# Vector-engine schedule of the attention stage's block loop: order of its instructions, and how it signals the scalar, tensor and sync engines

A Trainium2 kernel in raw Bass, reviewed for correctness before it was run.

## The reference

~~~python
import numpy as np
import jax
import jax.numpy as jnp
def _softmax(x, axis=-1):
    return jax.nn.softmax(x, axis=axis)
def _gelu(x):
    return jax.nn.gelu(x, approximate=True)
def _silu(x):
    return jax.nn.silu(x)
def _sigmoid(x):
    return jax.nn.sigmoid(x)
def _layernorm(x, axis=-1, eps=1e-05):
    m = jnp.mean(x, axis=axis, keepdims=True)
    v = jnp.var(x, axis=axis, keepdims=True)
    return (x - m) / jnp.sqrt(v + eps)
def _scatter_add(tgt, idx, src, axis=0):
    return tgt.at[idx].add(src)
def _segment_sum(src, seg, n):
    return jax.ops.segment_sum(src, seg, n)
kernel_name = 'mk_gnn_preln_d4_gnn_r16_e0aee0'
def setup_inputs(seed: int=0):
    np.random.seed(seed)
    _w = jnp.asarray
    def _rec_inputs():
        import jax
        import jax.numpy as jnp
        _gk = jax.random.key(seed)
        x = -1.686e-05 + 1 * jax.random.normal(jax.random.fold_in(_gk, 1), (6250, 16), jnp.float32)
        _s = jax.random.randint(jax.random.fold_in(_gk, 2), (100000,), 0, 6250, jnp.int32)
        _d = jax.random.randint(jax.random.fold_in(_gk, 3), (100000,), 0, 6250, jnp.int32)
        _loop = jnp.arange(6250, dtype=jnp.int32)
        src = jnp.concatenate([_s, _d, _loop])
        dst = jnp.concatenate([_d, _s, _loop])
        _o = jnp.argsort(dst, stable=True)
        src = src[_o]
        dst = dst[_o]
        edge_attr_16 = -3.57403e-05 + 0.999761 * jax.random.normal(jax.random.fold_in(_gk, 12), (206250, 16), jnp.float32)
        edge_attr_6 = -1.02531e-05 + 0.999808 * jax.random.normal(jax.random.fold_in(_gk, 13), (206250, 6), jnp.float32)
        return (x, src, dst, edge_attr_16, edge_attr_6)
    x, src, dst, edge_attr_16, edge_attr_6 = _rec_inputs()
    def _L0_gnn_setup():
        import jax, jax.numpy as jnp
        import numpy as np
        N = 31250
        E = 500000
        C = 16
        def gcn_conv(x, edge_index, W):
            n = x.shape[0]
            h = x @ W
            loops = jnp.arange(n, dtype=edge_index.dtype)
            src = jnp.concatenate([edge_index[0], loops])
            dst = jnp.concatenate([edge_index[1], loops])
            deg = jax.ops.segment_sum(jnp.ones_like(dst, dtype=h.dtype), dst, num_segments=n)
            dinv = jnp.where(deg > 0, jax.lax.rsqrt(deg), 0.0)
            norm = dinv[src] * dinv[dst]
            msg = h[src] * norm[:, None]
            return jax.ops.segment_sum(msg, dst, num_segments=n)
        key = jax.random.key(seed)
        ks = jax.random.split(key, 8)
        xx = jax.random.normal(ks[0], (N, C), dtype=jnp.float32)
        edge_index = jax.random.randint(ks[1], (2, E), 0, N, dtype=jnp.int64)
        W_gcn = jax.random.normal(ks[2], (C, 3 * C), dtype=jnp.float32) / np.sqrt(C)
        W1 = jax.random.normal(ks[3], (3 * C, 32), dtype=jnp.float32) / np.sqrt(3 * C)
        b1 = jnp.zeros((32,), dtype=jnp.float32)
        W2 = jax.random.normal(ks[4], (32, C), dtype=jnp.float32) / np.sqrt(32)
        b2 = jnp.zeros((C,), dtype=jnp.float32)
        return {'xx': xx, 'edge_index': edge_index, 'W_gcn': W_gcn, 'W1': W1, 'b1': b1, 'W2': W2, 'b2': b2}
    _L0_gnn_all = _L0_gnn_setup()
    _L0_gnn_in = {k: v for k, v in _L0_gnn_all.items() if k in ('W_gcn', 'W1', 'b1', 'W2', 'b2')}
    del _L0_gnn_all
    def _L1_gnn_setup():
        import jax, jax.numpy as jnp
        import numpy as np
        N_NODES = 6250
        N_EDGES = 100000
        IN_DIM = 16
        OUT_DIM = 16
        E_DIM = 6
        EDGE_H = 64
        BN_EPS = 1e-05
        key = jax.random.key(seed)
        ks = jax.random.split(key, 8)
        h = jax.random.normal(ks[0], (N_NODES, IN_DIM), dtype=jnp.float32)
        efeat = jax.random.normal(ks[1], (N_EDGES, E_DIM), dtype=jnp.float32)
        src = jax.random.randint(ks[2], (N_EDGES,), 0, N_NODES, dtype=jnp.int32)
        dst = jax.random.randint(ks[3], (N_EDGES,), 0, N_NODES, dtype=jnp.int32)
        W1 = jax.random.normal(ks[4], (E_DIM, EDGE_H), dtype=jnp.float32) * 0.1
        b1 = jnp.zeros((EDGE_H,), dtype=jnp.float32)
        W2 = jax.random.normal(ks[5], (EDGE_H, IN_DIM * OUT_DIM), dtype=jnp.float32) * 0.1
        b2 = jnp.zeros((IN_DIM * OUT_DIM,), dtype=jnp.float32)
        bias = jnp.zeros((OUT_DIM,), dtype=jnp.float32)
        gamma = jnp.ones((OUT_DIM,), dtype=jnp.float32)
        beta = jnp.zeros((OUT_DIM,), dtype=jnp.float32)
        return {'h': h, 'efeat': efeat, 'src': src, 'dst': dst, 'W1': W1, 'b1': b1, 'W2': W2, 'b2': b2, 'bias': bias, 'gamma': gamma, 'beta': beta}
    _L1_gnn_all = _L1_gnn_setup()
    _L1_gnn_in = {k: v for k, v in _L1_gnn_all.items() if k in ('W1', 'b1', 'W2', 'b2', 'bias', 'gamma', 'beta')}
    del _L1_gnn_all
    def _L2_gnn_setup():
        import jax, jax.numpy as jnp
        import numpy as np
        STALK_DIM = 16
        N_NODES = 3125
        N_EDGES = 25000
        HIDDEN = 64
        key = jax.random.key(seed)
        k1, k2, k3, k4 = jax.random.split(key, 4)
        d = STALK_DIM
        x = jax.random.normal(k1, (N_NODES, d), dtype=jnp.float32)
        edge_index = jax.random.randint(k2, (2, N_EDGES), 0, N_NODES, dtype=jnp.int64)
        W1 = jax.random.normal(k3, (HIDDEN, 2 * d), dtype=jnp.float32) * (1.0 / np.sqrt(2 * d))
        b1 = jnp.zeros((HIDDEN,), dtype=jnp.float32)
        W2 = jax.random.normal(k4, (d, HIDDEN), dtype=jnp.float32) * (1.0 / np.sqrt(HIDDEN))
        b2 = jnp.zeros((d,), dtype=jnp.float32)
        return {'x': x, 'edge_index': edge_index, 'W1': W1, 'b1': b1, 'W2': W2, 'b2': b2}
    _L2_gnn_all = _L2_gnn_setup()
    _L2_gnn_in = {k: v for k, v in _L2_gnn_all.items() if k in ('W1', 'b1', 'W2', 'b2')}
    del _L2_gnn_all
    def _L3_gnn_setup():
        import jax, jax.numpy as jnp
        import numpy as np
        N_NODES = 1875
        N_EDGES = 18750
        IN_FEATS = 16
        OUT_FEATS = 16
        EDGE_DIM = 16
        key = jax.random.key(seed)
        ks = jax.random.split(key, 8)
        feat = jax.random.normal(ks[0], (N_NODES, IN_FEATS), dtype=jnp.float32)
        efeat = jax.random.normal(ks[1], (N_EDGES, EDGE_DIM), dtype=jnp.float32)
        W_msg = jax.random.normal(ks[2], (EDGE_DIM, IN_FEATS * OUT_FEATS), dtype=jnp.float32) * 0.1
        b_msg = jnp.zeros((IN_FEATS * OUT_FEATS,), dtype=jnp.float32)
        W_attn = jax.random.normal(ks[3], (EDGE_DIM, IN_FEATS * OUT_FEATS), dtype=jnp.float32) * 0.1
        b_attn = jnp.zeros((IN_FEATS * OUT_FEATS,), dtype=jnp.float32)
        src = jax.random.randint(ks[4], (N_EDGES,), 0, N_NODES, dtype=jnp.int32)
        dst = jax.random.randint(ks[5], (N_EDGES,), 0, N_NODES, dtype=jnp.int32)
        return {'feat': feat, 'efeat': efeat, 'W_msg': W_msg, 'b_msg': b_msg, 'W_attn': W_attn, 'b_attn': b_attn, 'src': src, 'dst': dst}
    _L3_gnn_all = _L3_gnn_setup()
    _L3_gnn_in = {k: v for k, v in _L3_gnn_all.items() if k in ('W_msg', 'b_msg', 'W_attn', 'b_attn')}
    del _L3_gnn_all
    return {'x': x, 'src': src, 'dst': dst, 'edge_attr_16': edge_attr_16, 'edge_attr_6': edge_attr_6, 'L0_gnn_W_gcn': _L0_gnn_in['W_gcn'], 'L0_gnn_W1': _L0_gnn_in['W1'], 'L0_gnn_b1': _L0_gnn_in['b1'], 'L0_gnn_W2': _L0_gnn_in['W2'], 'L0_gnn_b2': _L0_gnn_in['b2'], 'L1_gnn_W1': _L1_gnn_in['W1'], 'L1_gnn_b1': _L1_gnn_in['b1'], 'L1_gnn_W2': _L1_gnn_in['W2'], 'L1_gnn_b2': _L1_gnn_in['b2'], 'L1_gnn_bias': _L1_gnn_in['bias'], 'L1_gnn_gamma': _L1_gnn_in['gamma'], 'L1_gnn_beta': _L1_gnn_in['beta'], 'L2_gnn_W1': _L2_gnn_in['W1'], 'L2_gnn_b1': _L2_gnn_in['b1'], 'L2_gnn_W2': _L2_gnn_in['W2'], 'L2_gnn_b2': _L2_gnn_in['b2'], 'L3_gnn_W_msg': _L3_gnn_in['W_msg'], 'L3_gnn_b_msg': _L3_gnn_in['b_msg'], 'L3_gnn_W_attn': _L3_gnn_in['W_attn'], 'L3_gnn_b_attn': _L3_gnn_in['b_attn']}
def reference(x, src, dst, edge_attr_16, edge_attr_6, L0_gnn_W_gcn, L0_gnn_W1, L0_gnn_b1, L0_gnn_W2, L0_gnn_b2, L1_gnn_W1, L1_gnn_b1, L1_gnn_W2, L1_gnn_b2, L1_gnn_bias, L1_gnn_gamma, L1_gnn_beta, L2_gnn_W1, L2_gnn_b1, L2_gnn_W2, L2_gnn_b2, L3_gnn_W_msg, L3_gnn_b_msg, L3_gnn_W_attn, L3_gnn_b_attn):
    import jax
    import jax.numpy as jnp
    def _L0_gnn_ref(xx, edge_index, W_gcn, W1, b1, W2, b2):
        import jax, jax.numpy as jnp
        import numpy as np
        N = 31250
        E = 500000
        C = 16
        def gcn_conv(x, edge_index, W):
            n = x.shape[0]
            h = x @ W
            loops = jnp.arange(n, dtype=edge_index.dtype)
            src = jnp.concatenate([edge_index[0], loops])
            dst = jnp.concatenate([edge_index[1], loops])
            deg = jax.ops.segment_sum(jnp.ones_like(dst, dtype=h.dtype), dst, num_segments=n)
            dinv = jnp.where(deg > 0, jax.lax.rsqrt(deg), 0.0)
            norm = dinv[src] * dinv[dst]
            msg = h[src] * norm[:, None]
            return jax.ops.segment_sum(msg, dst, num_segments=n)
        features = gcn_conv(xx, edge_index, W_gcn)
        update = jax.nn.relu(features @ W1 + b1) @ W2 + b2
        return xx + update
    def _L1_gnn_ref(h, efeat, src, dst, W1, b1, W2, b2, bias, gamma, beta):
        import jax, jax.numpy as jnp
        import numpy as np
        N_NODES = 6250
        N_EDGES = 100000
        IN_DIM = 16
        OUT_DIM = 16
        E_DIM = 6
        EDGE_H = 64
        BN_EPS = 1e-05
        E = efeat.shape[0]
        N = h.shape[0]
        w = jax.nn.relu(efeat @ W1 + b1) @ W2 + b2
        w = w.reshape(E, IN_DIM, OUT_DIM)
        msg = jnp.einsum('ei,eio->eo', h[src], w)
        agg = jax.ops.segment_sum(msg, dst, num_segments=N)
        deg = jax.ops.segment_sum(jnp.ones((E,), h.dtype), dst, num_segments=N)
        out = agg / jnp.maximum(deg, 1.0)[:, None] + bias
        r = jax.nn.relu(out)
        mean = jnp.mean(r, axis=0)
        var = jnp.mean((r - mean) ** 2, axis=0)
        return (r - mean) * jax.lax.rsqrt(var + BN_EPS) * gamma + beta
    def _L2_gnn_ref(x, edge_index, W1, b1, W2, b2):
        import jax, jax.numpy as jnp
        import numpy as np
        STALK_DIM = 16
        N_NODES = 3125
        N_EDGES = 25000
        HIDDEN = 64
        d = x.shape[1]
        n = x.shape[0]
        src, dst = (edge_index[0], edge_index[1])
        xs, xd = (x[src], x[dst])
        def reflection(a, b):
            h = jax.nn.relu(jnp.concatenate([a, b], axis=1) @ W1.T + b1)
            return h @ W2.T + b2
        def householder(v):
            vn = v / jnp.maximum(jnp.linalg.norm(v, axis=1, keepdims=True), 1e-12)
            return jnp.eye(d, dtype=v.dtype)[None] - 2.0 * vn[:, :, None] * vn[:, None, :]
        F_s = householder(reflection(xs, xd))
        F_d = householder(reflection(xd, xs))
        L_sd = -jnp.einsum('eki,ekj->eij', F_s, F_d)
        ones_e = jnp.ones(src.shape[0], dtype=x.dtype)
        deg = jnp.zeros(n, dtype=x.dtype).at[src].add(ones_e).at[dst].add(ones_e)
        deg_inv_sqrt = 1.0 / jnp.sqrt(jnp.maximum(deg, 1e-05))
        coef = deg_inv_sqrt[src] * deg_inv_sqrt[dst]
        msg_s = coef[:, None] * jnp.einsum('eij,ej->ei', L_sd, xd)
        msg_d = coef[:, None] * jnp.einsum('eji,ej->ei', L_sd, xs)
        out = x - jnp.zeros_like(x).at[src].add(msg_s) - jnp.zeros_like(x).at[dst].add(msg_d)
        return jax.nn.relu(out)
    def _L3_gnn_ref(feat, efeat, W_msg, b_msg, W_attn, b_attn, src, dst):
        import jax, jax.numpy as jnp
        import numpy as np
        N_NODES = 1875
        N_EDGES = 18750
        IN_FEATS = 16
        OUT_FEATS = 16
        EDGE_DIM = 16
        N, in_f = feat.shape
        E = efeat.shape[0]
        w_m = (efeat @ W_msg + b_msg).reshape(E, in_f, -1)
        w_a = (efeat @ W_attn + b_attn).reshape(E, in_f, -1)
        h_src = feat[src][:, :, None]
        e1 = w_m * h_src
        e2 = w_a * h_src
        seg_max = jax.ops.segment_max(e2, dst, num_segments=N)
        ex = jnp.exp(e2 - seg_max[dst])
        denom = jax.ops.segment_sum(ex, dst, num_segments=N)
        attn = ex / denom[dst]
        ft = jax.ops.segment_sum(e1 * attn, dst, num_segments=N)
        return ft.sum(axis=1)
    edge_index = jnp.stack([src, dst])
    h = jnp.maximum(_layernorm(x, axis=-1), 0.0)
    x = x + _L0_gnn_ref(h, edge_index, L0_gnn_W_gcn, L0_gnn_W1, L0_gnn_b1, L0_gnn_W2, L0_gnn_b2)
    h = jnp.maximum(_layernorm(x, axis=-1), 0.0)
    x = x + _L1_gnn_ref(h, edge_attr_6, src, dst, L1_gnn_W1, L1_gnn_b1, L1_gnn_W2, L1_gnn_b2, L1_gnn_bias, L1_gnn_gamma, L1_gnn_beta)
    h = jnp.maximum(_layernorm(x, axis=-1), 0.0)
    x = x + _L2_gnn_ref(h, edge_index, L2_gnn_W1, L2_gnn_b1, L2_gnn_W2, L2_gnn_b2)
    h = jnp.maximum(_layernorm(x, axis=-1), 0.0)
    x = x + _L3_gnn_ref(h, edge_attr_16, L3_gnn_W_msg, L3_gnn_b_msg, L3_gnn_W_attn, L3_gnn_b_attn, src, dst)
    return x
_drawn_inputs = setup_inputs
def setup_inputs(seed=0):
    import zlib
    import numpy as np
    out = dict(_drawn_inputs(seed))
    spreads = {'L0_gnn_b1': (0.0, 0.1),
     'L0_gnn_b2': (0.0, 0.1),
     'L1_gnn_b1': (0.0, 0.1),
     'L1_gnn_b2': (0.0, 0.1),
     'L1_gnn_bias': (0.0, 0.1),
     'L1_gnn_gamma': (1.0, 0.2),
     'L1_gnn_beta': (0.0, 0.1),
     'L2_gnn_b1': (0.0, 0.789),
     'L2_gnn_b2': (0.0, 0.722),
     'L3_gnn_b_msg': (0.0, 0.1),
     'L3_gnn_b_attn': (0.0, 0.1)}
    factors = {}
    for name, (base, spread) in spreads.items():
        noise = np.random.default_rng([zlib.crc32(name.encode()), seed]).standard_normal(out[name].shape)
        drawn = base * np.exp(spread * noise) if base else spread * noise
        out[name] = jnp.asarray(drawn.astype(out[name].dtype))
    for name, factor in factors.items():
        out[name] = (out[name] * factor).astype(out[name].dtype)
    return out
~~~

## The kernel before

This version passed the check below.

Parts that the change does not touch are left out, as marked.

~~~python
from contextlib import ExitStack
import concourse.bass as bass
from concourse import mybir
from concourse.alu_op_type import AluOpType as ALU
F32 = mybir.dt.float32
BF16 = mybir.dt.bfloat16
F16 = mybir.dt.float16
I32 = mybir.dt.int32
F32R = mybir.dt.float32r
ACT = mybir.ActivationFunctionType
AX = mybir.AxisListType
P = 128
N = 6250
C = -(-N // P)
NP = C * P
E = 206250
L = -(-E // P)
D = 16
J = 26
NB = L // J
QB = 4
LQ = 440
NQ = P * LQ
NBQ = LQ // QB
EQ = P * L // 4
RW = 32
SKIP_QUAD = 1 << 18
NLO = P // D
NHI = NP // NLO
T2 = 18
S3 = 3 * 256
BIG = 1e30
SKIP = 8192
SKIP_EDGE = 1 << 18
EPS = 1e-5
NC = 7
NBLK = 8
GW = 4
NPIECE = 3
NEXACT = 2
HIGH_BITS = -(1 << 12)
GP = 3
NPUT = 20
NHEAD_PUT = 8
RE = 256
NHEAD = P * L // RE
GH = 7
JP = J - GP * GW
assert NHEAD * RE == P * L and C % GH == 0 and NB * J == L and NB % 2 == 0 and NBQ * QB == LQ and NBQ % 2 == 0 and EQ * 4 == P * L
assert P * L + 3 * (N + 1) <= 4 * NQ
class Chain:
    def __init__(self, eng, sem):
        self.eng, self.sem, self.n, self.base = eng, sem, 0, 0
    def do(self, ins):
        ins.then_inc(self.sem, 1)
        self.n += 1
        return self.n
    def wait(self, n):
        self.eng.wait_ge(self.sem, self.base + n)
    def sync(self):
# ... lines 61 to 72 left out
def gnn_kernel(nc, a, out):
    ctx = ExitStack()
    def sb(name, shape, dt=F32, c=ctx):
        return c.enter_context(nc.sbuf_tensor(name, shape, dt))
    def ps(name, shape, c, dt=F32):
        return c.enter_context(nc.psum_tensor(name, shape, dt))
    def sem(name, c=ctx):
        return c.enter_context(nc.semaphore(name))
    def dram(name, shape, dt=F32):
        return nc.dram_tensor(name, shape, dt, kind="Internal").ap()
# ... lines 83 to 94 left out
    with ctx:
# ... lines 96 to 143 left out
        def stage(name):
            c = ExitStack()
            return (c, lambda n, s, dt=F32: sb(f"{name}_{n}", s, dt, c),
                    lambda n: ps(f"{name}_{n}", [P, 512], c),
                    lambda *names: [semaphore(name, n) for n in names])
        by_indirect = {f"rows_of{n}" for n in range(-(-C // GW))} | {"found0", "found1", "got0", "got1", "got_a0", "got_a1", "got_b0", "got_b1", "sc0", "sc1", "cd", "g", "begin", "at", "got_l0", "got_l1", "got_r0", "got_r1", "gb",
                       "own", "put", "at0", "at1", "at2", "ln0", "ln1", "rest"}
        def semaphore(name, n):
# ... lines 152 to 186 left out
        class At:
# ... lines 188 to 195 left out
            def plus(self, d):
                return At(self.k + d, self.i)
        def walk(e, n, step, ch=None, per=0, head=0, tail=2):
            for k in range(head):
                step(At(k))
# ... lines 201 to 414 left out
        def norm_and_table(k):
            c, sbl, psl, seml = stage(f"norm{k}")
            with c:
# ... lines 418 to 421 left out
                if k == 1:
                    NT = -(-C // NBLK)
# ... lines 424 to 427 left out
                with nc.Block() as block:
                    @block.vector
                    def _(e):
# ... lines 431 to 434 left out
                        if k == 2:
                            ch.do(e.memset(row[:, :, D + 1:T2], 1.0))
                            ch.to(e.tensor_copy(row[:, :, D:D + 1], dis[:, :, None]))
                            for n, (c0, c1) in enumerate(halves):
                                X, A, T, H = (t[:, c0:c1, :] for t in (x, agg, tmp, h))
# ... lines 440 to 489 left out
                    def _(e):
                        for n, (c0, c1) in enumerate(halves):
                            e.wait_ge(s_var, n + 1)
                            e.activation(v1[:, c0:c1], v2[:, c0:c1], ACT.Sqrt, bias=eps[:, 0:1], scale=1.0 / D).then_inc(s_std, 1)
                        if k == 1:
                            for q in range(2):
# ... lines 496 to 526 left out
                    if k == 2:
                        @block.gpsimd
                        def _(e):
                            for n, (c0, c1) in enumerate(halves):
                                e.wait_ge(s_row, n + 1)
                                for q in range(c0, c1):
                                    if q == C - 4:
                                        e.wait_ge(s_tab, 16 * len(halves))
                                        e.indirect_dma_start(out=at_run[:, :], out_offset=None, in_=tab[2],
                                                             in_offset=indices(first_node, 0)).then_inc(s_at, 16)
# ... lines 537 to 546 left out
                    def _(e):
# ... lines 548 to 552 left out
                        for n, (c0, c1) in enumerate(halves):
                            e.wait_ge(s_row, n + 1)
                            e.dma_start(by_node(tab[k])[:, c0:c1, :], row[:, c0:c1, :]).then_inc(s_tab, 16)
                        e.wait_ge(s_tab, 16 * len(halves))
        s_turns = sem("turns")
        def turn_wait(e, s, value):
# ... lines 559 to 573 left out
        def node_sums(k, last, sent=None, from_src=None):
            c, sbl, psl, seml = stage(f"sums{k}")
            with c:
# ... lines 577 to 605 left out
                with nc.Block() as block:
# ... lines 607 to 680 left out
                    def update_and_norm(e, ch):
# ... lines 682 to 687 left out
                        for n, (c0, c1) in enumerate(halves):
                            X, A, T, H = (t[:, c0:c1, :] for t in (x, agg, tmp, h))
# ... lines 690 to 708 left out
                    if k == 2:
                        @block.scalar
                        def _(e):
                            for n, (c0, c1) in enumerate(halves):
                                e.wait_ge(s_var, n + 1)
                                e.activation(v1[:, c0:c1], v2[:, c0:c1], ACT.Sqrt, bias=eps[:, 0:1], scale=1.0 / D).then_inc(s_std, 1)
                    @block.vector
                    def _(e):
# ... lines 717 to 736 left out
                    def _(e):
# ... lines 738 to 743 left out
                        for q in range(C):
                            e.indirect_dma_start(out=agg[:, q, :], out_offset=None, in_=runs[k],
                                                 in_offset=indices(last_edge, q)
                                                 ).then_inc(s_gb if k == 2 and q >= halves[0][1] else s_g, 16)
                    @block.sync
                    def _(e):
# ... lines 750 to 772 left out
        def node_update(last):
            c, sbl, psl, seml = stage("gcn_nodes")
            with c:
                H0 = 32
                groups = [(g, min(g + GW, C)) for g in range(0, C, GW)]
                NGR = len(groups)
# ... lines 779 to 1177 left out
        JJ = J // 2
        QT = 4
        WT = JJ * P // QT
        GN = 2
        BY_ACT = (NC, 4)
        JN = J - GN * GW
        NG = -(-J // 4)
        with c:
            W1, W2 = sbl("W1", [H1, H1]), sbl("W2", [P, 256])
            PARTS = ((0, 8, 1), (8, 16, 3), (16, JN, 4))
# ... lines 1188 to 1215 left out
            with nc.Block() as block:
# ... lines 1217 to 1429 left out
                def _(e):
# ... lines 1431 to 1449 left out
                    def mask(at, g):
# ... lines 1451 to 1453 left out
                        e.scalar_tensor_tensor(out=held[q][:, :], in0=blk[at.b][:, g, :], scalar=blk_of[:, 0:1],
                                               in1=pacc[:, :], op0=ALU.is_equal, op1=ALU.mult).then_inc(s_mask, 1)
                    def times(at, g):
                        q = (at.b * NG + g) % 2
                        n = min(4 * g + 4, J) - 4 * g
# ... lines 1459 to 1474 left out
                    def step(at):
# ... lines 1476 to 1479 left out
                        for pair in ((0, 1), (2, 3), (4, 5), (6,)):
                            for g in pair:
                                if g >= 3:
                                    ch.wait(added[g - 3])
                                times(at, g)
                            for g in pair:
# ... lines 1486 to 1508 left out
        with c:
# ... lines 1510 to 1515 left out
            with nc.Block() as block:
# ... lines 1517 to 1526 left out
                def _(e):
                    e.wait_ge(s_m, 2)
                    e.activation(std[:, :], pv[:, 0:D], ACT.Sqrt, bias=eps[:, 0:1], scale=1.0 / N).then_inc(s_std, 1)
                @block.vector
                def _(e):
# ... lines 1532 to 1559 left out
        JH = J // 2
        NR = 4
        BY_ACT = (2, 5, 8, 11)
        NA = len(BY_ACT)
        BY_DVE = [j for j in range(J) if j % JH not in BY_ACT]
        JD = len(BY_DVE)
        HH = NHI // 2
        NP2 = QB // 2
        NBL = NBQ // NP2
        W = 2 * D + 2
        with c:
# ... lines 1571 to 1626 left out
            with nc.Block() as block:
# ... lines 1628 to 1673 left out
                def _(e):
# ... lines 1675 to 1697 left out
                    def step(at):
# ... lines 1699 to 1702 left out
                        if at.k < NBL:
                            lines(at)
                    walk(e, NB, step, head=2, tail=8)
                @block.tensor
                def _(e):
# ... lines 1708 to 1727 left out
                    def phase(at, half, sums=()):
# ... lines 1729 to 1735 left out
                        for col in range(JH):
                            vectors(at, half, col)
                            if col % 2 and rest:
                                add(*rest.pop(0))
                        for q in rest:
# ... lines 1741 to 1772 left out
                    phase(At(1), 0)
                    walk(e, NB, step, head=2)
                @block.scalar
                def _(e):
# ... lines 1777 to 1791 left out
                    def high_rows(at, half):
# ... lines 1793 to 1796 left out
                        for n, col in enumerate(BY_ACT):
                            e.activation(hot_act[half][:, n, :], number[:, :], ACT.Square, scale=-1.0,
                                         bias=src_hi[:, bass.ds(at.of(J, half * JH + col), 1)]).then_inc(s_sq, 1)
                        e.wait_ge(s_sq, at.of(2 * NA, (half + 1) * NA))
                        e.activation(hot_act[half][:, :, :], hot_act[half][:, :, :], ACT.Relu, scale=-1.0,
                                     bias=ones[:, 0:1]).then_inc(s_act, 1)
                    def phase(at, part, digits=None, rows=None):
                        for pair in range(2):
                            for t in (2 * pair, 2 * pair + 1):
                                e.wait_ge(s_z[t], at.of(2, part + 1))
                            if pair == 0 and (at.k > 0 or part > 0):
                                e.wait_ge(s_used, at.of(2, part))
                            e.activation(zT.rearrange("p j t f -> p t j f")[:, 2 * pair:2 * pair + 2, :, :],
# ... lines 1810 to 1860 left out
                    phase(At(1), 0, (At(1), 0), (At(0), 0))
                    walk(e, NB, step, head=2, tail=4)
                @block.vector
                def _(e):
# ... lines 1865 to 1901 left out
                    for part in range(NPIECE):
                        ch.to(e.tensor_copy(b2_parts[:, part, :], b2[:, :]))
                        if part < NPIECE - 1:
                            ch.to(e.tensor_tensor(b2[:, :], b2[:, :], b2_parts[:, part, :], ALU.subtract))
                    e.sem_inc(s_parts, 1)
                    two = [P, JH, 2, D]
                    def rows(t):
                        return t.rearrange("p f j -> p (f j)")
# ... lines 1910 to 1940 left out
                    def messages(at, half):
                        gj = got[at.b][:, half * JH:(half + 1) * JH, :]
                        xs, xd = gj[:, :, D:2 * D], gj[:, :, 0:D]
                        V = vec[half]
                        u, w = V[:, :, 0, :], V[:, :, 1, :]
                        m = mid[:, :, :, :]
                        def both(t):
                            return t[:, :, None, :].to_broadcast(two)
                        def tt(out, in0, in1, op=ALU.mult):
                            return lambda: e.tensor_tensor(out, in0, in1, op)
# ... lines 1951 to 1954 left out
                        return [
# ... lines 1956 to 1963 left out
                            [tt(second[:, :, :], first[:, :, :], uw[:, :, None].to_broadcast([P, JH, 2]))],
                            [tt(second[:, :, :], dots[:, :, 3:5], second[:, :, :], ALU.subtract)],
                            [tt(second[:, :, 0], second[:, :, 0], cc[:, :, 1]), tt(second[:, :, 1], second[:, :, 1], cc[:, :, 0]),
                             tt(term[:, :, :, :], first[:, :, :, None].to_broadcast(two), V[:, :, :, :])],
                            [tt(mid[:, :, 0, :], xs, term[:, :, 0, :], ALU.subtract),
                             tt(mid[:, :, 1, :], xd, term[:, :, 1, :], ALU.subtract)],
                            [tt(term[:, :, 0, :], second[:, :, 0][:, :, None].to_broadcast([P, JH, D]), w),
                             tt(term[:, :, 1, :], second[:, :, 1][:, :, None].to_broadcast([P, JH, D]), u)],
                            [tt(m, m, term[:, :, :, :], ALU.subtract)],
                            [tt(sent[:, :, :], mid[:, :, 1, :], by_lane(1)),
                             tt(msgT[at.b][:, :, 1 + half * JH:1 + (half + 1) * JH].rearrange("p f j -> p j f"),
                                mid[:, :, 0, :], by_lane(0))],
                        ]
                    def widened(at, half):
# ... lines 1978 to 1983 left out
                        def left(part):
                            out = bits[:, part + 1, :, :] if part == NPIECE - 2 else sent[:, :, :]
                            return lambda: e.tensor_tensor(out, sent[:, :, :], bits[:, part, :, :], ALU.subtract)
                        def spread(part):
                            return lambda: e.tensor_tensor(
# ... lines 1989 to 1992 left out
                    def half_step(at, half, chosen=True):
                        nxt = at.plus(1)
                        cols = [j for j in BY_DVE if j // JH == half] if chosen else []
                        if at.k < NB - 1:
# ... lines 1997 to 2006 left out
                            for k, level in enumerate(levels + widened(nxt, half)):
                                if k == n_msg + 4 and nxt.k >= 2:
                                    e.wait_ge(s_acc, at.of(J, (half + 1) * JH - J + NR))
                                for make in level:
                                    n = ch.do(make())
                                if k == 4 and then.k < NB:
                                    turned(then, 1 - half)
                                if cols and k % 2 == 0:
                                    choose(at, cols.pop(0))
                                ch.wait(n)
                                if k == n_msg - 1:
                                    e.sem_inc(s_vfree, 1)
# ... lines 2019 to 2037 left out
                    hold(At(2))
                    walk(e, NB, step, ch, 2 * 29 + 5, head=2, tail=10)
                    e.wait_ge(s_acc, NB * J + NR)
                    e.wait_ge(s_out, NB)
# ... lines 2042 to 2065 left out
        CH = D * D
        E4 = 4 * QB
        with c:
            banks = ExitStack()
            S = [sbl(f"S{b}", [P, QB, S3]) for b in range(2)]
            carried, scale, drop = (src_lo[:, c0:c1] for c0, c1 in ((0, 2 * CH), (2 * CH, 3 * CH), (3 * CH, 4 * CH)))
            off = src_lo[0:1, 4 * CH:6 * CH]
            Wc = src_hi[:, 0:2 * CH]
# ... lines 2074 to 2077 left out
            T = [sb(f"attn_T{b}", [P, QB, 2, 4, CH], c=banks) for b in range(2)]
            X = sb("attn_X", [P, QB, 2, 4, CH], c=banks)
            passes = [flat(t)[:, 0:QB * P].rearrange("p (q n) -> p q n", n=P) for t in (tmp, h)]
            two = sb("attn_two", [P, QB, 2, CH], c=banks)
            pw = [ps(f"attn_w{q}", [P, 1024], banks) for q in range(2)]
            pq = [ps(f"attn_q{q}", [P, 512], banks) for q in range(2)]
            pturn = ps("attn_turn", [P, 512], banks)
            s_w, s_v, s_one, s_turn, s_ef, s_t, s_prod, s_quad, s_state, s_sub, s_top, s_x, s_less, s_scale = seml(
                "w", "v", "one", "turn", "ef", "t", "prod", "quad", "state", "sub", "top", "x", "less", "scale")
            s_carried, s_pass, s_at, s_mk, s_ids = seml("carried", "pass", "line_at", "mk", "ids")
            s_col = seml(*(f"col{n}" for n in range(4)))
            s_got_a, s_got_b, s_line, s_ln, s_tops, s_sc = (
# ... lines 2090 to 2093 left out
            EH = E4 // 2
            with nc.Block() as block:
                @block.sync
                def _(e):
# ... lines 2098 to 2116 left out
                    def keep_tops(at):
                        turn_wait(e, s_top, at.of(1, 1))
                        e.dma_start(top_rows[:, at.cols(QB), :], S[at.b][:, :, 0:CH]).then_inc(s_tops[at.b], 16)
                    def keep(at):
                        if at.k < NBQ - 1:
                            keep_tops(at.plus(1))
                        if at.k < NBQ - 4:
                            load_next(at.plus(2))
                        turn_wait(e, s_state, at.of(QB, QB + 2))
                        e.dma_start(sum_rows[:, at.cols(QB), :], S[at.b][:, :, CH:]).then_inc(s_sc[at.b], 16)
                    keep_tops(At(0))
                    walk(e, NBQ, keep, tail=4)
                    for b in range(2):
                        e.wait_ge(s_tops[b], 16 * (NBQ // 2))
                        e.wait_ge(s_sc[b], 16 * (NBQ // 2))
                @block.gpsimd
                def _(e):
# ... lines 2134 to 2154 left out
                    def step(at):
                        sources(at, 0)
                        if at.k < NBQ - 1:
                            lines(at.plus(1))
                        sources(at, 1)
                    lines(At(0))
                    walk(e, NBQ, step, head=2)
                @block.tensor
                def _(e):
# ... lines 2164 to 2180 left out
                    def quad_sum(at, q, between=None):
# ... lines 2182 to 2184 left out
                        for n in range(4):
                            e.matmul(to, ident[:, :], X[:, q, :, n, :], start=n == 0, stop=False)
                            if between and n == 2:
                                between()
                        if q == 0:
                            turn_wait(e, s_pass, at.of(QB, QB))
                            turn_wait(e, s_carried, at.of(1, 1))
                        else:
                            turn_wait(e, s_state, at.of(QB, q + 2))
                        before = carried[:, :] if q == 0 else S[at.b][:, q - 1, CH:]
                        e.matmul(pq[q % 2][:, :], passes[at.b][:, q, :], before, start=False, stop=True).then_inc(s_quad, 1)
                    def step(at):
                        prev, nxt = at.plus(-1), at.plus(1)
                        for q in range(1, QB):
                            if at.k > 0:
                                quad_sum(prev, q)
                            if q == 2 and at.k < NBQ - 2:
                                turned(at.plus(2))
                            if at.k < NBQ - 1:
                                matrices(nxt, q)
                        quad_sum(at, 0, (lambda: matrices(at.plus(2), 0)) if at.k < NBQ - 2 else None)
                    turned(At(0))
                    for q in range(QB):
                        matrices(At(0), q)
                    turned(At(1))
                    matrices(At(1), 0)
                    walk(e, NBQ, step, head=2)
                    for q in range(1, QB):
                        quad_sum(At(NBQ - 1), q)
                @block.scalar
                def _(e):
                    e.sem_inc(s_ef, 1)
                    e.sem_inc(s_state, 2)
                    def line_index(at):
                        if at.k >= 2:
                            e.wait_ge(s_ln[at.b], at.half(16 * NP2, 0))
                        e.copy(line_at[at.b][:, :], edges_of[:, bass.ds(at.of(QB, NP2), NP2)]).then_inc(s_at, 1)
                    def marks(at):
                        e.wait_ge(s_ln[at.b], at.half(16 * NP2, 16 * NP2))
                        e.copy(line[at.b][:, NP2:, :, D + 1], void[:, bass.ds(at.of(QB, NP2), NP2), :]).then_inc(s_mk, 1)
                    def features(at):
                        e.wait_ge(s_turn, at.of(1, 1))
                        e.copy(efT[at.b].rearrange("p q n -> p (q n)"), pturn[:, :]).then_inc(s_ef, 1)
                    def passing(at):
                        if at.k >= 2:
                            e.wait_ge(s_quad, at.of(QB, -QB))
                        for q in range(QB):
                            e.activation(passes[at.b][:, q, :], ident[:, :], ACT.Copy,
                                         scale=same_q[:, bass.ds(at.of(QB, q), 1)]).then_inc(s_pass, 1)
                    def weights(at, q):
                        e.wait_ge(s_sub, at.of(1, 1))
                        if at.k > 0:
                            e.wait_ge(s_quad, at.of(QB, q + 1 - QB))
                        e.activation(X[:, q, 0, :, :], T[at.b][:, q, 0, :, :], ACT.Exp).then_inc(s_x, 1)
                    def scales(at):
                        e.wait_ge(s_top, at.of(1, 1))
                        e.activation(drop[:, :], drop[:, :], ACT.Relu, scale=-1.0).then_inc(s_less, 1)
                        e.wait_ge(s_less, at.of(1, 1))
                        e.activation(scale[:, :], drop[:, :], ACT.Exp, scale=-1.0).then_inc(s_scale, 1)
                    def put_state(at, q):
                        e.wait_ge(s_quad, at.of(QB, q + 1))
                        if q == 0 and at.k >= 2:
                            e.wait_ge(s_sc[at.b], at.half(16, 0))
                        e.copy(S[at.b][:, q, CH:], pq[q % 2][:, :]).then_inc(s_state, 1)
                    def step(at):
                        prev = at.plus(-1)
                        if at.k < NBQ - 2:
                            marks(at.plus(2))
                        if at.k < NBQ - 4:
                            line_index(at.plus(4))
                        if at.k > 0:
                            put_state(prev, 1)
                            put_state(prev, 2)
                        if at.k < NBQ - 2:
                            features(at.plus(2))
                        scales(at)
                        weights(at, 0)
                        if at.k > 0:
                            put_state(prev, 3)
                        for q in range(1, QB):
                            weights(at, q)
                        if at.k < NBQ - 1:
                            passing(at.plus(1))
                        put_state(at, 0)
                    for k in range(2):
                        line_index(At(k))
                    marks(At(0))
                    line_index(At(2))
                    features(At(0))
                    marks(At(1))
                    line_index(At(3))
                    features(At(1))
                    passing(At(0))
                    walk(e, NBQ, step, head=2, tail=4)
                    for q in range(1, QB):
                        put_state(At(NBQ - 1), q)
                @block.vector
                def _(e):
                    ch = Chain(e, s_v)
                    ch.do(e.memset(Wc[:, :], 0.0))
                    ch.do(e.memset(off[:, 0:CH], -BIG))
                    ch.do(e.memset(off[:, CH:], 0.0))
                    ch.do(e.memset(S[1][:, QB - 1, 0:CH], -BIG))
                    ch.do(e.memset(S[1][:, QB - 1, CH:], 0.0))
                    ch.tell(s_one)
                    e.sem_inc(s_t, 2)
                    def times(at, q):
                        if q == 0 and at.k >= 2:
                            e.wait_ge(s_prod, at.of(QB, -QB))
                        if q % 2 == 0:
                            e.wait_ge(s_got[q // 2][at.b], at.half(16 * EH, 16 * EH))
                        for half in range(2):
                            for n in (2 * half, 2 * half + 1):
                                e.wait_ge(s_col[n], at.of(QB, q + 1))
                            e.tensor_tensor(
                                T[at.b][:, q, :, 2 * half:2 * half + 2, :].rearrange("p t n (i o) -> p n t i o", o=D),
                                pw[half].rearrange("p (n t i o) -> p n t i o", n=2, t=2, o=D),
                                got[at.b][:, 4 * q + 2 * half:4 * q + 2 * half + 2, :].rearrange(
                                    "p n (t i) -> p n t i", t=2)[:, :, :, :, None].to_broadcast([P, 2, 2, D, D]),
                                ALU.mult).then_inc(s_t, 1)
                    def ids_of(at):
                        e.wait_ge(s_ln[at.b], at.half(16 * NP2, 16 * NP2))
                        ids = line[at.b].bitcast(I32)[:, NP2:, :, D + 2]
                        e.scalar_tensor_tensor(out=ids, in0=void[:, bass.ds(at.of(QB, NP2), NP2), :], scalar=float(NP), in1=ids, op0=ALU.mult,
                                               op1=ALU.add).then_inc(s_ids, 1)
                    def larger(out, one, other):
                        return e.scalar_tensor_tensor(out=out, in0=one, scalar=1.0, in1=other, op0=ALU.mult, op1=ALU.max)
                    def a_block(at):
                        Sb, Tb, So = S[at.b], T[at.b], S[1 - at.b]
                        nxt, more = at.plus(1), at.k < NBQ - 1
                        def forward(q):
                            return ch.do(e.scalar_tensor_tensor(
                                out=Sb[:, q, 0:CH], in0=So[:, QB - 1, 0:CH] if q == 0 else Sb[:, q - 1, 0:CH],
                                scalar=apart_q[:, bass.ds(at.of(QB, q), 1)], in1=Sb[:, q, 0:CH], op0=ALU.add, op1=ALU.max))
                        def back(q):
                            return ch.do(e.scalar_tensor_tensor(
                                out=Sb[:, q, 0:CH], in0=Sb[:, q + 1, 0:CH], scalar=apart_q[:, bass.ds(at.of(QB, q + 1), 1)],
                                in1=Sb[:, q, 0:CH], op0=ALU.add, op1=ALU.max))
                        def below(q):
                            return ch.do(e.scalar_tensor_tensor(
                                out=Tb[:, q, 0, :, :], in0=Tb[:, q, 0, :, :], scalar=1.0,
                                in1=Sb[:, q, None, 0:CH].to_broadcast([P, 4, CH]), op0=ALU.mult, op1=ALU.subtract))
                        def product(q):
                            e.wait_ge(s_x, at.of(QB, q + 1))
                            e.scalar_tensor_tensor(out=X[:, q, 1, :, :], in0=Tb[:, q, 1, :, :], scalar=1.0,
                                                   in1=X[:, q, 0, :, :], op0=ALU.mult, op1=ALU.mult).then_inc(s_prod, 1)
                        if more:
                            times(nxt, 0)
                        e.wait_ge(s_t, at.of(2 * QB, 2 * QB + 2))
                        ch.to(larger(two[:, :, :, :].rearrange("p q n c -> p q (n c)"),
                                     Tb[:, :, 0, 0:2, :].rearrange("p q n c -> p q (n c)"),
                                     Tb[:, :, 0, 2:4, :].rearrange("p q n c -> p q (n c)")))
                        if at.k >= 2:
                            e.wait_ge(s_tops[at.b], at.half(16, 0))
                        ch.to(larger(Sb[:, :, 0:CH], two[:, :, 0, :], two[:, :, 1, :]))
                        n = forward(0)
                        if at.k < NBQ - 2:
                            ids_of(at.plus(2))
                        if more:
                            times(nxt, 1)
                        ch.wait(n)
                        for q in range(1, QB):
                            ch.wait(forward(q))
                        for q in range(QB - 2, -1, -1):
                            n = back(q)
                            below(q + 1)
                            ch.wait(n)
                        ch.do(e.scalar_tensor_tensor(out=drop[:, :], in0=So[:, QB - 1, 0:CH], scalar=1.0, in1=Sb[:, 0, 0:CH],
                                                     op0=ALU.mult, op1=ALU.subtract))
                        ch.tell(s_top)
                        below(0)
                        ch.tell(s_sub)
                        if more:
                            times(nxt, 2)
                        product(0)
                        e.wait_ge(s_scale, at.of(1, 1))
                        e.wait_ge(s_state, at.of(QB, 2))
                        ch.do(e.scalar_tensor_tensor(out=carried[:, :].rearrange("p (t c) -> p t c", t=2),
                                                     in0=So[:, QB - 1, CH:].rearrange("p (t c) -> p t c", t=2), scalar=1.0,
                                                     in1=scale[:, None, :].to_broadcast([P, 2, CH]),
                                                     op0=ALU.mult, op1=ALU.mult))
                        product(1)
                        ch.tell(s_carried)
                        if more:
                            times(nxt, 3)
                        product(2)
                        product(3)
                    for k in range(2):
                        ids_of(At(k))
                    for q in range(QB):
                        times(At(0), q)
                    walk(e, NBQ, a_block, ch, 2 + QB + QB - 1 + 1 + QB + 1, head=4)
                    e.wait_ge(s_state, NBQ * QB + 2)
            banks.close()
            TT = sbl("TT", [P, 6, P])
            Mx = sbl("Mx", [P, 2, P])
            ea, eb = sbl("ea", [P, 2, P]), sbl("eb", [P, 2, P])
            apT = sbl("apT", [P, P])
            sh = sbl("sh", [P, 6, P])
            cin = sbl("cin", [P, S3])
            own = sbl("own", [P, S3])
            top = sbl("top", [P, CH])
            e1, e2 = sbl("e1", [P, CH]), sbl("e2", [P, CH])
            row = sbl("row", [P, T2])
            more = sbl("more", [P, C, T2])
            sizes = (8, 8, 8, 8, 8, 6, 3)
            first = [sum(sizes[:k]) for k in range(len(sizes) + 1)]
            arrived = [16 * sum(sizes[k % 3:k + 1:3]) for k in range(len(sizes))]
            assert first[-1] == C
            st = [sbl(f"st{q}", [P, sizes[0], 2 * CH]) for q in range(3)]
            inv = [sbl(f"inv{q}", [P, sizes[0], CH]) for q in range(2)]
            times = sbl("times", [P, sizes[0], CH])
            tiny = sbl("tiny", [P, 1])
            last_state = S[1][:, QB - 1, :]
            pT, pB = psl("turn0"), psl("turn1")
            pC, pD = psl("back0"), psl("back1")
            s_u, s_pt, s_d, s_ex, s_sh, s_pb, s_own, s_mrg, s_put, s_at0, s_at1, s_done, s_more = seml(
                "u", "pt", "d", "ex", "sh", "pb", "own", "mrg", "put", "at0", "at1", "done", "more")
            s_at2, s_tiny, s_inv, s_inv_part, s_read = seml("at2", "tiny", "inv", "inv_part", "read")
            s_at = (s_at0, s_at1, s_at2)
            def of_inputs(t):
                return t.rearrange("p g (i o) -> p g o i", i=D)
            with nc.Block() as block:
                @block.tensor
                def _(e):
                    for k in range(6):
                        e.transpose((pT, pB)[k // 4][:, k % 4 * P:(k % 4 + 1) * P],
                                    last_state[:, k * P:(k + 1) * P], ident[:, :]).then_inc(s_pt, 1)
                    e.wait_ge(s_sh, 1)
                    for k in range(6):
                        e.transpose((pC, pD)[k // 4][:, k % 4 * P:(k % 4 + 1) * P], sh[:, k, :], ident[:, :]).then_inc(s_pb, 1)
# ... lines 2416 to 2436 left out
                def _(e):
# ... lines 2438 to 2444 left out
                    for k, size in enumerate(sizes):
# ... lines 2446 to 2450 left out
                        e.wait_ge(s_inv_part, k + 1)
                        e.activation(near, near, ACT.Exp, scale=-1.0).then_inc(s_inv, 1)
                @block.vector
                def _(e):
# ... lines 2455 to 2467 left out
                    ch.sync()
                    ch.do(e.tensor_tensor(ea[:, :, 1:P], Mx[:, :, 0:P - 1], Mx[:, :, 1:P], ALU.subtract))
                    ch.do(e.tensor_tensor(eb[:, :, :], TT[:, 0:2, :], Mx[:, :, :], ALU.subtract))
                    ch.sync()
                    ch.do(e.tensor_scalar(ea[:, :, :], ea[:, :, :], 0.0, None, ALU.min))
# ... lines 2473 to 2488 left out
                    ch.to(e.tensor_tensor(top[:, :], cin[:, 0:CH], own[:, 0:CH], ALU.max))
                    ch.do(e.tensor_tensor(e1[:, :], own[:, 0:CH], top[:, :], ALU.subtract))
                    ch.do(e.tensor_tensor(e2[:, :], cin[:, 0:CH], top[:, :], ALU.subtract))
                    ch.tell(s_d)
                    e.wait_ge(s_ex, 4)
# ... lines 2494 to 2507 left out
                    for k, size in enumerate(sizes):
                        e.wait_ge(s_at[k % 3], arrived[k])
                        e.wait_ge(s_inv, k + 1)
                        den, num, near = st[k % 3][:, 0:size, 0:CH], st[k % 3][:, 0:size, CH:], inv[k % 2][:, 0:size, :]
                        ch.do(e.tensor_tensor(times[:, 0:size, :], den, near, ALU.mult))
                        ch.to(e.tensor_tensor(num, num, near, ALU.mult))
                        e.sem_inc(s_read, 1)
                        ch.to(e.scalar_tensor_tensor(out=num, in0=times[:, 0:size, :], scalar=-2.0, in1=num, op0=ALU.add, op1=ALU.mult))
                        ch.to(e.tensor_reduce(agg[:, first[k]:first[k + 1], :], of_inputs(num), AX.X, ALU.add))
                        e.sem_inc(s_done, 1)
# ... lines 2518 to 2533 left out
_WEIGHTS = ["L0_gnn_W_gcn", "L0_gnn_W1", "L0_gnn_W2", "L1_gnn_W1", "L3_gnn_W_msg", "L3_gnn_W_attn"]
_COLUMNS = ["L0_gnn_b1"]
_ROWS = ["L0_gnn_b2", "L1_gnn_b1", "L1_gnn_b2", "L1_gnn_bias", "L1_gnn_gamma", "L1_gnn_beta", "L2_gnn_b1",
         "L2_gnn_b2", "L3_gnn_b_msg", "L3_gnn_b_attn"]
def kernel(**inputs):
# ... lines 2539 to 2570 left out
    a = {k: nc.dram_tensor(f"in_{k}", v.shape, mybir.dt.from_np(v.dtype), kind="ExternalInput").ap()
         for k, v in arrays.items()}
    out = nc.dram_tensor("out_x", (P, C, D), F32, kind="ExternalOutput").ap()
# ... lines 2574 to 2578 left out
~~~

## The change

The per-block vector work of the edge-softmax stage is interleaved more finely, so that independent products fill the gaps while a dependent step drains. `times` can now issue one half at a time, and those halves sit between the two maxima and the forward scan. The signals `s_sub`, `s_top` and `s_carried` move from a chain synchronisation followed by a separate increment onto the producing instructions. The vector engine therefore no longer stalls to publish them, and the chain's count per block shrinks to match.

~~~diff
--- before.py
+++ after.py
@@ -2231,9 +2231,9 @@
                         for q in range(QB):
                             e.activation(passes[at.b][:, q, :], ident[:, :], ACT.Copy,
                                          scale=same_q[:, bass.ds(at.of(QB, q), 1)]).then_inc(s_pass, 1)
                     def weights(at, q):
-                        e.wait_ge(s_sub, at.of(1, 1))
+                        e.wait_ge(s_sub, at.of(QB, QB))
                         if at.k > 0:
                             e.wait_ge(s_quad, at.of(QB, q + 1 - QB))
                         e.activation(X[:, q, 0, :, :], T[at.b][:, q, 0, :, :], ACT.Exp).then_inc(s_x, 1)
                     def scales(at):
@@ -2287,14 +2287,14 @@
                     ch.do(e.memset(S[1][:, QB - 1, 0:CH], -BIG))
                     ch.do(e.memset(S[1][:, QB - 1, CH:], 0.0))
                     ch.tell(s_one)
                     e.sem_inc(s_t, 2)
-                    def times(at, q):
-                        if q == 0 and at.k >= 2:
+                    def times(at, q, halves=(0, 1)):
+                        if q == 0 and at.k >= 2 and 0 in halves:
                             e.wait_ge(s_prod, at.of(QB, -QB))
-                        if q % 2 == 0:
+                        if q % 2 == 0 and 0 in halves:
                             e.wait_ge(s_got[q // 2][at.b], at.half(16 * EH, 16 * EH))
-                        for half in range(2):
+                        for half in halves:
                             for n in (2 * half, 2 * half + 1):
                                 e.wait_ge(s_col[n], at.of(QB, q + 1))
                             e.tensor_tensor(
                                 T[at.b][:, q, :, 2 * half:2 * half + 2, :].rearrange("p t n (i o) -> p n t i o", o=D),
@@ -2320,61 +2320,67 @@
                             return ch.do(e.scalar_tensor_tensor(
                                 out=Sb[:, q, 0:CH], in0=Sb[:, q + 1, 0:CH], scalar=apart_q[:, bass.ds(at.of(QB, q + 1), 1)],
                                 in1=Sb[:, q, 0:CH], op0=ALU.add, op1=ALU.max))
                         def below(q):
-                            return ch.do(e.scalar_tensor_tensor(
+                            e.scalar_tensor_tensor(
                                 out=Tb[:, q, 0, :, :], in0=Tb[:, q, 0, :, :], scalar=1.0,
-                                in1=Sb[:, q, None, 0:CH].to_broadcast([P, 4, CH]), op0=ALU.mult, op1=ALU.subtract))
+                                in1=Sb[:, q, None, 0:CH].to_broadcast([P, 4, CH]), op0=ALU.mult, op1=ALU.subtract).then_inc(s_sub, 1)
                         def product(q):
                             e.wait_ge(s_x, at.of(QB, q + 1))
                             e.scalar_tensor_tensor(out=X[:, q, 1, :, :], in0=Tb[:, q, 1, :, :], scalar=1.0,
                                                    in1=X[:, q, 0, :, :], op0=ALU.mult, op1=ALU.mult).then_inc(s_prod, 1)
                         if more:
-                            times(nxt, 0)
+                            times(nxt, 0, (0,))
                         e.wait_ge(s_t, at.of(2 * QB, 2 * QB + 2))
-                        ch.to(larger(two[:, :, :, :].rearrange("p q n c -> p q (n c)"),
-                                     Tb[:, :, 0, 0:2, :].rearrange("p q n c -> p q (n c)"),
-                                     Tb[:, :, 0, 2:4, :].rearrange("p q n c -> p q (n c)")))
+                        n = ch.do(larger(two[:, :, :, :].rearrange("p q n c -> p q (n c)"),
+                                         Tb[:, :, 0, 0:2, :].rearrange("p q n c -> p q (n c)"),
+                                         Tb[:, :, 0, 2:4, :].rearrange("p q n c -> p q (n c)")))
+                        if more:
+                            times(nxt, 0, (1,))
                         if at.k >= 2:
                             e.wait_ge(s_tops[at.b], at.half(16, 0))
-                        ch.to(larger(Sb[:, :, 0:CH], two[:, :, 0, :], two[:, :, 1, :]))
-                        n = forward(0)
+                        ch.wait(n)
+                        n = ch.do(larger(Sb[:, :, 0:CH], two[:, :, 0, :], two[:, :, 1, :]))
                         if at.k < NBQ - 2:
                             ids_of(at.plus(2))
+                        ch.wait(n)
+                        n = forward(0)
                         if more:
-                            times(nxt, 1)
+                            times(nxt, 1, (0,))
                         ch.wait(n)
-                        for q in range(1, QB):
-                            ch.wait(forward(q))
+                        n = forward(1)
+                        if more:
+                            times(nxt, 1, (1,))
+                        for q in range(2, QB):
+                            ch.wait(n)
+                            n = forward(q)
+                        ch.wait(n)
                         for q in range(QB - 2, -1, -1):
                             n = back(q)
                             below(q + 1)
                             ch.wait(n)
-                        ch.do(e.scalar_tensor_tensor(out=drop[:, :], in0=So[:, QB - 1, 0:CH], scalar=1.0, in1=Sb[:, 0, 0:CH],
-                                                     op0=ALU.mult, op1=ALU.subtract))
-                        ch.tell(s_top)
+                        e.scalar_tensor_tensor(out=drop[:, :], in0=So[:, QB - 1, 0:CH], scalar=1.0, in1=Sb[:, 0, 0:CH],
+                                               op0=ALU.mult, op1=ALU.subtract).then_inc(s_top, 1)
                         below(0)
-                        ch.tell(s_sub)
                         if more:
                             times(nxt, 2)
                         product(0)
                         e.wait_ge(s_scale, at.of(1, 1))
                         e.wait_ge(s_state, at.of(QB, 2))
-                        ch.do(e.scalar_tensor_tensor(out=carried[:, :].rearrange("p (t c) -> p t c", t=2),
-                                                     in0=So[:, QB - 1, CH:].rearrange("p (t c) -> p t c", t=2), scalar=1.0,
-                                                     in1=scale[:, None, :].to_broadcast([P, 2, CH]),
-                                                     op0=ALU.mult, op1=ALU.mult))
+                        e.scalar_tensor_tensor(out=carried[:, :].rearrange("p (t c) -> p t c", t=2),
+                                               in0=So[:, QB - 1, CH:].rearrange("p (t c) -> p t c", t=2), scalar=1.0,
+                                               in1=scale[:, None, :].to_broadcast([P, 2, CH]),
+                                               op0=ALU.mult, op1=ALU.mult).then_inc(s_carried, 1)
                         product(1)
-                        ch.tell(s_carried)
                         if more:
                             times(nxt, 3)
                         product(2)
                         product(3)
                     for k in range(2):
                         ids_of(At(k))
                     for q in range(QB):
                         times(At(0), q)
-                    walk(e, NBQ, a_block, ch, 2 + QB + QB - 1 + 1 + QB + 1, head=4)
+                    walk(e, NBQ, a_block, ch, 2 + QB + QB - 1, head=4)
                     e.wait_ge(s_state, NBQ * QB + 2)
             banks.close()
             TT = sbl("TT", [P, 6, P])
             Mx = sbl("Mx", [P, 2, P])
~~~

## The check

The check is the build for the chip, then a run in the instruction-level simulator with its race detector on. The run must end, and the outputs must be finite and agree with the reference within bounds. The ways it can end:

A. it passes
B. a data race: two accesses to the same memory (SBUF, PSUM or DRAM) that nothing orders, a PSUM bank conflict among them
C. a semaphore race: a wait that different increments can meet, or an increment or clear that is not ordered with a wait and can change what the wait sees
D. deadlock or hang: instructions wait on each other for ever, whether the build finds the cycle, the simulator stops, or the run times out
E. NaN or inf turns up in an output or on the way
F. wrong values: finite, but they differ from the reference by more than the check allows
G. a read of memory that was never written or still holds another tile's data, or an access out of bounds
H. the build refuses the kernel: no space, an operand or instruction that the hardware rules do not allow, or a check of the builder such as low-precision accumulation
I. the chip stops the program with an error

## The review, before the run

**Chain count.** A block now makes these chain increments: two `larger`, four `forward`, three `back`. That is 9, and `walk` is given `2 + QB + QB - 1` = 9. The branches on `at.k` and `more` guard only `times` and `ids_of`, which use `s_t` and `s_ids`, so the count is the same in head, loop and tail.

**`s_sub`.** `below` runs for q = 3, 2, 1 in the back loop and for 0 after `drop`, giving four increments per block and 4(k+1) after block k. `weights` waits for `at.of(QB, QB)` = 4k+4, so all four are required even for q = 0. Block k+1 cannot add to it early, because `product` of block k waits on `s_x`, which follows `weights`. The last value is 440, the same as `s_prod`.

**`s_top`.** It fires when the `drop` instruction completes. Every `back` was waited on before that instruction was issued, so `keep_tops` reads settled tops. The `below(0)` still in flight only reads them. `scales` needs only `drop`, whose next write follows the wait on `s_scale`.

**`s_carried`.** There is one increment per block, on the instruction that writes `carried`, and `quad_sum` waits for k+1. The next write of `carried` follows `e.wait_ge(s_state, at.of(QB, 2))`, which implies that the matmul reading it has ended. For `scale`, the scalar engine rewrites it in block k+1 only after `put_state(at, 0)` of block k. That waits on `s_quad`, hence on `s_carried`, hence on the read of `scale`.

**Place of least trust: accesses that left the chain.** `below`, `drop` and `carried` are no longer waited on directly, and vector program order alone does not make a dependent read safe.
- `below` writes `T[b][:, q, 0]`, and `times` two blocks later overwrites it. The path is `s_sub`, `weights`, `s_x`, `product`, then `s_prod` >= 4(k-1), which covers all products through block k-2.
- `below` reads the tops of `S[b]`, and `larger` overwrites them two blocks later. The vector engine has waited on `s_x` in between.
- `drop` reads `So[:, QB - 1, 0:CH]`, which the next block's `larger` rewrites. The wait on `s_scale` orders it.
- `carried` reads the sums in `So`, and `put_state` rewrites them only after `s_quad`.

**Forward scan.** `forward(1)` follows the wait on `forward(0)`. The loop then waits on 1, issues 2, waits on 2 and issues 3, and a final `ch.wait(n)` covers 3 before `back(2)`. The second `larger` waits for the first through `n`. `forward(0)` waits for the second, with `ids_of` in the gap.

**Split `times`.** Halves are still issued in the order (q,0), (q,1), so each `s_t` value names the same product and `pw` is released in the same order. The waits on `s_prod` and `s_got` are taken with half 0, and half 1 follows on the same engine. Each half keeps its own `s_col` waits. The wait for 2·QB·(k+1)+2 on `s_t` still covers every product of block k, and the products for the next block only add beyond it.

**Deadlock.** `ids_of(at.plus(2))` still follows both halves of `times(nxt, 0)` and precedes `times(nxt, 1)`. It moves only ahead of `forward(0)`, whose increment no other engine needs. The first `larger` needs only vector products, so delaying half 1 past it starves nobody. The tensor engine's wait for `pw` is met by products issued earlier in the vector stream. `times(nxt, 2)` and `times(nxt, 3)` keep their places relative to the products.

**End of stage.** The last `s_sub`, `s_top` and `s_carried` increments are all waited on. The final `s_state` wait covers the products before `banks.close()`.

**Numerics, shapes, memory.** Operands, operations and allocations are unchanged. No new reads, dtypes or PSUM banks appear.

The remaining doubt lies in code not shown: `walk`, `turn_wait`, and any other use of `s_sub`.

A 92%, B 3%, C 1%, D 2%, E 0.3%, F 1%, G 0.3%, H 0.3%, I 0.1%

Forecast: A.

## The result

The version passed the check. It also gave the right result on a Trainium2 chip.

## Which parts matter

Each of these was run through the same check:

- the change without its part at lines 2235 to 2235 (from `e.wait_ge(s_sub, at.of(1, 1))`) of the kernel before: failed with a data race ("RaceCondition: Single-core race (core 0) / READ(attn_T0) without proper synchronization with prior op WRITE(attn_T0) which is DVE instruction #8757, but this READ is only synchronized with DVE instructions through #8756. / Prior Instruction I-15359 : DVE TensorScalarPtr out=[dt.float32@attn_T0_set:[[8192, 128], [1, 1024]]] in=[dt.float32@attn_T0_set:[[8192, 128], [1, 1024]], 1, dt.float32@attn_S0_set:[[3072, 128], [0, 4], [1, 256]]] op0=AluOpType.mult reverse0=False op1=AluOpType.subtract reverse1=False apply_transpose=False is_tensor_scalar_addr=False i")
- the change without its part at lines 2324 to 2326 (from `return ch.do(e.scalar_tensor_tensor(`) of the kernel before: was refused by the build ("AssertionError: (26, 18) /   line 2281, in gnn_kernel: @block.vector /   line 2382, in _: walk(e, NBQ, a_block, ch, 2 + QB + QB - 1, head=4)")
- the change without its part at lines 2332 to 2347 (from `times(nxt, 0)`) of the kernel before: passed the check

## Why

**The `s_sub` threshold carries the most weight.** `below` now ends in `.then_inc(s_sub, 1)` and runs four times a block, in the order 3, 2, 1, 0. After block k the count is 4k+4, and `e.wait_ge(s_sub, at.of(QB, QB))` asks for exactly that. Since `below(0)` is the last of the four, `weights(at, 0)`, which reads the slice that `below(0)` writes, needs the full count.

The run without that line shows the cost of a wrong number. `at.of(1, 1)` asks for k+1. In block 0 the first increment, from `below(3)`, meets it. From block 1 on, the 4k increments of earlier blocks already meet it.

What still orders the read then is `scales(at)`, which comes before `weights(at, 0)` in the scalar stream and waits for `s_top`, the increment on `drop`. The instruction issued right after `drop` is `below(0)`. The report fits this: the read of `attn_T0` is synchronized through DVE #8756, and the unordered write is #8757, a multiply-subtract with `attn_S0` broadcast `[0, 4]`. The report prints no offset, so naming `below(0)` is an inference, though a close one. A threshold of `at.of(QB, q + 1)` would look natural and be met by `below(3)` when q = 0 (not run).

**The chain count has to move with the increments.** Two `larger`, four `forward` and three `back` make 9, and `walk` is told `2 + QB + QB - 1`. The run with `below` put back on `ch.do` was refused with `(26, 18)`: twice 13 against twice 9. So an assertion reached through the `walk` call, the kernel's own helper, catches a stale count here at build time. That variant also leaves `s_sub` with no increment in the code shown, so `weights` would wait for ever; the build stopped before that could be seen (not run).

**`s_top` and `s_carried` on their producers.** The back loop ends each pass with `ch.wait(n)`, so `back(0)` has completed before `drop` reads `Sb[:, 0, 0:CH]`. `keep_tops` therefore reads final tops, and the `below(0)` that follows only reads them. Issuing `drop` before that last wait would leave a same-engine dependent read uncovered (not run); the Trainium skill's VectorE page says program order alone does not make such a read safe. `s_carried` has one increment a block, and `quad_sum` waits for it before its q = 0 matmul reads `carried`.

**Reuse of buffers without a chain wait.**
- The vector engine writes `drop` again only after `e.wait_ge(s_scale, at.of(1, 1))`. That wait also covers the old read of `So`, because `scales` waited for `s_top` first.
- `carried` is written again after `e.wait_ge(s_state, at.of(QB, 2))`, which is reached only once the matmul that read it has ended.
- `scale` is rewritten after `put_state(at, 0)`, whose `s_quad` increment comes after the wait for `s_carried`.
- `T[at.b]` is refilled after `e.wait_ge(s_prod, at.of(QB, -QB))`. Each counted product waited on `s_x`, hence on `weights`, hence on `s_sub`.

**The finer interleaving.** `times` keeps the order (q, 0), (q, 1), so every value of `s_t` names the same product as before. Each dependent step of the scan keeps a `ch.wait(n)` in front of it. With lines 2332 to 2347 put back, the check also passes. The old opening and the new signals therefore agree, and correctness does not hang on this part.

**What stays open.** No run isolates the `s_top` or `s_carried` edits; for those the passing whole and the code decide. `Chain`, `walk` and `turn_wait` are only partly visible, and no timing is shown, so whether the new order is faster is unknown.

## On a chip

A simulator pass leaves open the rates at which real engines signal each other: the Trainium skill's page "VectorE: DVE Perf Modes" warns that dense completion increments from one engine can deadlock another on trn2. By the code, the block loop's counted chain, `s_sub`, `s_top` and `s_carried` completion increments stay at 15 a block (15 before; 9 + 4 + 1 + 1 after). The result states that this version also gave the right result on a chip.

## The review in hindsight

The forecast was right. The step that decided it was "`weights` waits for `at.of(QB, QB)` = 4k+4, so all four are required even for q = 0"; the race in the run without that line confirms it. The count of 9 for the chain is confirmed by the refused build, which compared 26 with 18.

The review put its least trust in the accesses that left the chain and closed each one with a named wait, as the code bears out. It did not go on to ask what would order `weights` if the threshold were too low. That question leads through `scales` and `s_top` to `below(0)`, the one `below` write of the block that is issued after `drop`.

One sentence is loose: "The branches on `at.k` and `more` guard only `times` and `ids_of`" overlooks `if at.k >= 2`, which guards the wait on `s_tops`. That branch holds no chain increment, so the count stands.

## What to carry to other kernels

When one increment per trip becomes several, recompute every wait on that semaphore from the order in which the increments fire: a threshold left at one per trip was met early here and gave a data race. When instructions leave a counted chain, change the stated count per trip in the same edit; here an assertion reached through the kernel's own `walk` caught the mismatch, and a kernel without such a helper may have no such check. For every access that no longer has a direct wait, find the wait or explicit drain that orders each later read of what it wrote and the next reuse of its buffer.
